# A change to a kernel

A Trainium2 kernel in raw Bass. Each change is traced through the code before it is run; then its result is given, and at the end why.

## The inputs

From the reference program:

~~~python
kernel_name = 'mk_perceiver_d1_seqx_r4_f44c73'
~~~

The reference program's inputs, by name, type and shape:

~~~text
x: float32 [16, 64, 512]
ctx_512: float32 [16, 1601, 128]
L0_xattn_Wq: float32 [512, 512]
L0_xattn_Wkv_expand: float32 [1024, 128]
L0_xattn_Wout: float32 [512, 512]
L0_attn_q_a_w: float32 [192, 512]
L0_attn_q_a_ln_w: float32 [192]
L0_attn_q_b_w: float32 [5120, 192]
L0_attn_kv_a_w: float32 [192, 512]
L0_attn_kv_a_ln_w: float32 [128]
L0_attn_kv_b_w: float32 [5120, 128]
L0_attn_o_w: float32 [512, 1280]
L0_ffn_gate_w: float32 [64, 512]
L0_ffn_gate_up_proj: float32 [64, 512, 384]
L0_ffn_down_proj: float32 [64, 192, 512]
L0_ffn_shared_gate_w: float32 [384, 512]
L0_ffn_shared_up_w: float32 [384, 512]
L0_ffn_shared_down_w: float32 [512, 384]
~~~

## The kernel

This version passes the check below. Parts that the changes do not touch are left out, as marked.

~~~python
from contextlib import ExitStack
import numpy as np
import concourse.bass as bass
from concourse import mybir
B, SQ, D = 16, 64, 512
TOK = B * SQ
P = 128
NT = TOK // P
KD = D // P
XH, XD, XL = 16, 32, 128
MH, DN, DR, DV = 20, 192, 64, 64
QR, KL = 192, 128
E, TOPK, CAP, FI = 64, 6, 128, 192
SI = 2 * FI
H3 = FI // 3
R = 4
ROWS = TOK + CAP
NEG = -1.0e30
FLOOR = -3.0e38
C_ID, C_MASK, C_BEFORE, C_IOTA, C_ONES = 0, 128, 256, 384, 512
C_COS, C_SIN, C_TOK = 640, 704, 768
C_SPARE, C_EPS5, C_EPS6, C_HEAD, C_COLS = 776, 777, 778, 779, 784
def constant_table():
# ... lines 24 to 36 left out
    c[:, C_COS:C_COS + DR] = np.tile(cos, (2, 1))
    c[:, C_SIN:C_SIN + DR] = np.tile(sin, (2, 1))
# ... lines 39 to 44 left out
def attend(units, between):
    o = []
    for u in range(len(units) + 3):
        if u < len(units):
            o.append(("S",) + units[u])
        o.extend(between.get(u, []))
        for lag, kind in ((1, "R"), (2, "T"), (3, "A")):
            if 0 <= u - lag < len(units):
                o.append((kind,) + units[u - lag])
    return o
def job(t, *names):
    return [("job", n, t) for n in names]
def keys(t, *groups):
    return [("K", ("A", g), t) for g in groups]
def second_and_next(t, cross=True, start=True):
    b = [(("B", k), t) for k in range(MH // 4)]
    a = [(("A", k), t + 1) for k in range(XH // 4)]
# ... lines 62 to 93 left out
        o += job(t + 1, "x2T")
    o += job(t, "o2") + [("stat", "ln3", t)]
    o += job(t + 2, "k") + keys(t + 2, 0, 1) if start else job(t, "u01" if cross else "d3")
    if cross:
        o += job(t + 1, "a")
    o.append(("norm", "ln3", t))
    if start:
        o += job(t + 2, "q")
    elif cross:
        o += job(t, "u02")
    return o + job(t, "x3T")
def last_steps(t):
    o = job(t, "gl1", "g10", "gt1") + [("exps", 1, t)] + job(t, "g11", "g12") + [("top", 1, t)] + job(t, "u10", "u11")
    o += [("rank", None, t)] + job(t, "u12", "d4") + [("slots", k, t) for k in range(NT)] + [("turn", None, t)]
    return o + job(t, "d5", "d6", "d7")
def first_steps():
    o = [("stat", "ln1", 0), ("norm", "ln1", 0), ("ctx", "ctx", 0)] + job(0, "v", "k") + keys(0, 0, 1) + job(0, "xT", "q")
    o += [("stat", "ln1", 1), ("norm", "ln1", 1)]
    o += attend([(("A", k), 0) for k in range(XH // 4)],
                {1: keys(0, 2), 2: [("ctx", "ctx", 1)] + keys(0, 3) + job(0, "M0"), 3: job(0, "M1"), 4: job(0, "M2"), 5: job(0, "M3")})
    o += job(0, "M4", "M5", "M6", "M7")
    o += job(1, "xT", "v") + job(0, "o") + [("stat", "ln2", 0), ("norm", "ln2", 0)] + job(0, "x2T", "M8")
    return o + job(1, "k") + keys(1, 0, 1) + job(0, "a") + job(1, "q") + job(0, "M9")
O2_BEGIN = 6
REPEATS = 3
FIRST = first_steps()
LOOP = second_and_next(0) + second_and_next(1)
LAST = second_and_next(6, start=False) + second_and_next(7, cross=False, start=False) + last_steps(7)
ALL = FIRST + [(k, n, t + 2 * i) for i in range(REPEATS) for k, n, t in LOOP] + LAST
NTH = {kind: {(n, t): c for c, (n, t) in enumerate((n, t) for k, n, t in ALL if k == kind)} for kind in ("job", "S")}
PER_LOOP = {kind: sum(k == kind for k, _, _ in LOOP) for kind in ("job", "S")}
NJOBS, NUNITS = len(NTH["job"]), len(NTH["S"])
assert PER_LOOP["job"] % 2 == 0 and PER_LOOP["S"] % 6 == 0
def nth(kind, name, i, t):
    if type(i) is int:
        return NTH[kind][name, t + 2 * i]
    n = [NTH[kind][name, t + 2 * k] - k * PER_LOOP[kind] for k in range(REPEATS)]
    assert min(n) == max(n), (name, t, n)
    return n[0]
def build(nc, x, ctxT, consts, wqT, wkvT, woutT, waT, lnq, lnkv, wqb, wqrT, wkb, wvbT, woT,
          gateT, gate_up, down, sgT, suT, sdT, out):
    fp32, u32 = mybir.dt.float32, mybir.dt.uint32
    ALU, ACT, AX = mybir.AluOpType, mybir.ActivationFunctionType, mybir.AxisListType
    hold = ExitStack()
    with hold:
        x3n_rows = nc.dram_tensor("x3n_rows", [ROWS, D], fp32).ap()
        sums = [nc.dram_tensor(f"sums{k}", [ROWS, D], fp32).ap() for k in range(2)]
        def sb(name, shape, dt=fp32):
            return hold.enter_context(nc.sbuf_tensor(name, shape, dt))
        cst = sb("cst", [P, C_COLS])
# ... lines 144 to 146 left out
        ARENA = 43700
        arena = sb("arena", [P, ARENA])
        used = [0]
        def take(*shape):
            n = int(np.prod(shape))
            v = arena[:, used[0]:used[0] + n]
            used[0] += n
            assert used[0] <= ARENA, used
            if len(shape) == 2:
                v = v.rearrange("p (a b) -> p a b", b=shape[1])
            elif len(shape) == 3:
                v = v.rearrange("p (a b c) -> p a b c", b=shape[1], c=shape[2])
            return v
# ... lines 160 to 174 left out
        mark = used[0]
        wqb0, wqb1, wkb0, wkb1 = take(MH, QR), take(MH, QR), take(MH, KL), take(MH, KL)
        end_attention = used[0]
        used[0] = mark
        WoT, v2, qr, c2T, ql = take(MH // 2, D), take(MH * DV), take(MH // 2, P), take(MH // 2, P), take(MH, P)
        qc0, qc1, klT = take(P), take(P), take(P)
        assert used[0] <= end_attention
        used[0] = 0
        WgT, WsgT, WsuT = take(KD, E), take(KD, SI), take(KD, SI)
        assert used[0] <= dead_at_last_two
        used[0] = dead_at_last_two
        WsdT = take(SI // P, D)
        assert used[0] <= dead_at_last_two + KD * D
        lgT, lg, ex = take(TOK), take(NT, E), take(NT, E)
        top_w, top_i, top_f = take(NT, 8), take(NT, 8).bitcast(u32), take(NT, 8)
        choice, chosen_by = take(NT * TOPK, E), take(NT, E)
        hid_second = take(SI // P, 512)
        assert used[0] <= dead_at_last_tile
        used[0] = dead_at_last_tile
        wgu, wd0, wd1 = take(R, KD, 2 * FI), take(R, D), take(R, D)
        gx, gxT, eo = take(R, D), take(2, D), take(R, D)
        silu_e, hid_e = take(2, 3 * P), take(2, 2 * P)
        idx_w = take(2, E)
        spare = take(E)
        gather_rows, add_rows = take(R).bitcast(u32), take(R).bitcast(u32)
        row_of = take(E).bitcast(u32)
        before, rank_of = take(NT, E), take(NT * TOPK)
        mark = used[0]
        hot = take(NT * TOPK, P)
        used[0] = mark
        scratch = take(NT * TOPK, E)
        used[0] = mark + NT * TOPK * P
        odd_sums = arena[:, used[0]:used[0] + NT * D].rearrange("p (a b) -> p a b", b=D)
        pair = take(NT * TOPK, 2, E)
        LN = ("ln1", "ln2", "ln3")
        stat = small[:, 0:6]
        mv = {n: small[:, 6 + 2 * k:8 + 2 * k] for k, n in enumerate(LN)}
        std = {n: small[:, 12 + k:13 + k] for k, n in enumerate(LN)}
        rstd = {n: small[:, 15 + k:16 + k] for k, n in enumerate(LN)}
        ss, rms, rrms = (small[:, 18 + 2 * k:20 + 2 * k] for k in range(3))
        lnq0, lnq1, lnk = small[:, 26:27], small[:, 27:28], small[:, 28:29]
        mx, nmx, den, rden = (sb(n, [P, 3, 4]) for n in ("mx", "nmx", "den", "rden"))
        mx8, sum8, rsum8 = small[:, 32:40], small[:, 40:48], small[:, 48:56]
        ident, mask = cst[:, C_ID:C_ID + P], cst[:, C_MASK:C_MASK + P]
        eps5, eps6 = cst[:, C_EPS5:C_EPS5 + 1], cst[:, C_EPS6:C_EPS6 + 1]
        def bank_pair(name):
            return [hold.enter_context(nc.psum_tensor(f"{name}{k}", [P, 512], fp32)) for k in range(2)]
        job_bank, s_bank, t_bank, a_bank = (bank_pair(n) for n in ("job_bank", "s_bank", "t_bank", "a_bank"))
        PER = {}
        def sem(name, per=0):
            s = hold.enter_context(nc.semaphore(name))
            PER[name] = per
            return s, name
        def at(s, i, k):
            return i * PER[s[1]] + k
        def tiles(i, t):
            return i * 2 + (t + 1)
        def units(name, i, t, behind=0):
            n = nth("S", name, i, t) + 1 - behind
            return n if type(i) is int else i * PER_LOOP["S"] + n
        def wait_unit(eng, s, name, i, t, behind=0):
            if nth("S", name, i, t) + 1 > behind:
                eng.wait_ge(s[0], units(name, i, t, behind))
# ... lines 238 to 241 left out
        copied = [sem(f"copied{k}") for k in range(2)]
# ... lines 243 to 251 left out
        dve_chain = sem("dve_chain")
        rows_stored = sem("rows_stored")
        rows_gone = sem("rows_gone")
        zeros_stored = sem("zeros_stored")
        def bank_of(i, name, t):
            return job_bank[nth("job", name, i, t) % 2]
        def jobs(i, n):
            return n // 2 + 1 if type(i) is int else i * (PER_LOOP["job"] // 2) + (n // 2 + 1)
        def wait_filled(eng, i, name, t):
            n = nth("job", name, i, t)
            eng.wait_ge(filled[n % 2][0], jobs(i, n))
        def wait_copied(eng, i, *names, free_for=None):
            latest = {}
            if free_for is not None:
                n = nth("job", free_for[0], i, free_for[1]) - 2
                latest[n % 2] = n
            for name, t in names:
                n = nth("job", name, i, t)
                latest[n % 2] = max(n, latest.get(n % 2, n))
            for slot, n in sorted(latest.items()):
                if n >= 0:
                    eng.wait_ge(copied[slot][0], jobs(i, n))
        JOBS_IN = [(NJOBS + 1) // 2, NJOBS // 2]
        def residual(i, t):
            return x_all[:, t] if type(i) is int else x_all[:, bass.ds(i * 2 + t, 1), :].rearrange("p o d -> p (o d)")
        def tokens(i, t):
            return slice(t * P, (t + 1) * P) if type(i) is int else bass.ds(i * (2 * P) + t * P, P)
        def all_steps(eng, do):
            for kind, name, t in FIRST:
                do(0, kind, name, t)
            with eng.Fori(0, REPEATS) as i:
                for kind, name, t in LOOP:
                    do(i, kind, name, t)
            for kind, name, t in LAST:
                do(0, kind, name, t)
        lg_exp, choice_ready = sem("lg_exp"), sem("choice_ready")
        before_ready, pos_filled = sem("before_ready"), sem("pos_filled")
        pair_ready, hot_ready = sem("pair_ready"), sem("hot_ready")
        table_filled, table_copied, table_turned = sem("table_filled"), sem("table_copied"), sem("table_turned")
        rows_known = sem("rows_known")
        pool_chain = sem("pool_chain")
        sums_stored = sem("sums_stored")
        w_loaded = [sem(f"w_loaded{r}", 64) for r in range(R)]
        gx_loaded = [sem(f"gx_loaded{r}", 16) for r in range(R)]
        gx_turned, gxT_copied = sem("gx_turned", R), sem("gxT_copied", R)
        gu_filled, silu_done, hid_ready = sem("gu_filled", R), sem("silu_done", R), sem("hid_ready", R)
        rows_copied = sem("rows_copied")
        eo_filled, eo_ready = sem("eo_filled", R), sem("eo_ready", R)
        added = [sem(f"added{k}", 8 * R) for k in range(2)]
# ... lines 301 to 306 left out
        def _(sp):
            sp.sem_inc(rows_gone[0], 1)
            xt = x.rearrange("(t p) d -> p t d", p=P)
            sp.dma_start(cst[:], consts).then_inc(loaded["consts"][0], 16)
            sp.dma_start(x_all[:, 0], xt[:, 0]).then_inc(loaded["x0"][0], 16)
            sp.dma_start(ctxT_all[:, 0:2 * P], ctxT[:, 0:2 * P]).then_inc(loaded["ctx0"][0], 16)
# ... lines 313 to 332 left out
            def load_expert(i, r):
                e = i * R + r
                sp.dma_start(wgu[:, r], gate_up[bass.ds(e, 1)].rearrange("o (k p) n -> p (o k) n", p=P)).then_inc(w_loaded[r][0], 16)
                rows = down[bass.ds(e, 1)].rearrange("o (f m) n -> m (o f) n", m=3)
                for m in range(3):
                    dst = wd1[0:H3, r] if m == 2 else wd0[m * H3:(m + 1) * H3, r]
                    sp.dma_start(dst, rows[m]).then_inc(w_loaded[r][0], 16)
# ... lines 340 to 382 left out
        def _(pool):
            def stand():
                nc.gpsimd.tensor_tensor(small[:, 61:62], eps5, eps5, ALU.add)
# ... lines 386 to 389 left out
            def step(i, kind, name, t):
# ... lines 391 to 397 left out
                elif kind == "K":
# ... lines 399 to 405 left out
                    nc.gpsimd.tensor_tensor(
                        kz[:, hg % 2], kT[:, hg].unsqueeze(1).to_broadcast([P, 4, P]),
                        cst[:, C_HEAD:C_HEAD + 4].unsqueeze(2).to_broadcast([P, 4, P]), ALU.mult).then_inc(kz_ready[0], 1)
                elif kind == "R":
                    n = nth("S", name, i, t)
                    wait_unit(pool, rden_ready, name, i, t)
                    nc.gpsimd.tensor_tensor(
                        probs[:, n % 3], probs[:, n % 3], rden[:, n % 3, :].unsqueeze(2).to_broadcast([P, 4, P]),
                        ALU.mult).then_inc(norm_done[0], 1)
                elif type(i) is int and (kind, name, t) in (("job", "x3T", NT - 1), ("top", 1, NT - 1)):
                    half = int(kind == "top")
                    if half == 0:
                        wait_copied(pool, 0, ("o2", t), ("x3T", t))
                    pool.wait_ge(choice_ready[0], half + 1)
                    for k in range(half * NT // 2, (half + 1) * NT // 2):
                        of = slice(k * TOPK, (k + 1) * TOPK)
                        nc.gpsimd.tensor_scalar(pair[:, of, 0], choice[:, of], cst[:, C_TOK + k:C_TOK + k + 1], None, ALU.mult)
                        nc.gpsimd.tensor_tensor(pair[:, of, 1], choice[:, of], top_w[:, k, 0:TOPK].unsqueeze(2).to_broadcast([P, TOPK, E]),
                                                ALU.mult).then_inc(pair_ready[0], 1)
            all_steps(pool, step)
            def rows_in_place(dst, e, n):
                nc.gpsimd.tensor_copy(dst, row_of[:, bass.ds(e, 1)]).then_inc(rows_copied[0], 1)
                pool.wait_ge(rows_copied[0], n + 1)
                stand()
            def gather(i, r, n):
                pool.wait_ge(gx_turned[0], i * R + (r + 1 - R))
                rows_in_place(gather_rows[:, r:r + 1], i * R + r, n)
                nc.gpsimd.indirect_dma_start(
                    gx[:, r], None, x3n_rows, bass.IndirectOffsetOnAxis(gather_rows[:, r:r + 1], 0)
                ).then_inc(gx_loaded[r][0], 16)
            def add(i, r, n):
                pool.wait_ge(eo_ready[0], at(eo_ready, i, r + 1))
                rows_in_place(add_rows[:, r:r + 1], i * R + r, n)
                nc.gpsimd.indirect_dma_start(
                    sums[r % 2], bass.IndirectOffsetOnAxis(add_rows[:, r:r + 1], 0), eo[:, r], None,
                    compute_op=ALU.add).then_inc(added[r % 2][0], 16)
            pool.wait_ge(rows_known[0], 1)
            pool.wait_ge(zeros_stored[0], 16 * (2 + ROWS // P))
# ... lines 444 to 448 left out
            pool.wait_ge(sums_stored[0], 32)
            def adds(i, last=False):
                for r in range(R):
                    if not last:
                        gather(i + 1, r, i * 2 * R + 2 * r)
                    if type(i) is not int or i * R + r >= 2:
                        pool.wait_ge(added[r % 2][0], at(added[r % 2], i, 16 * (r // 2)))
                    add(i, r, i * 2 * R + (r if last else 2 * r + 1))
# ... lines 457 to 461 left out
        def _(act):
            act.wait_ge(loaded["consts"][0], 16)
            def step(i, kind, name, t):
                def to(dst, src=None):
                    wait_filled(act, i, name, t)
                    n = nth("job", name, i, t)
                    return nc.scalar.copy(dst, job_bank[n % 2][:, :] if src is None else src).then_inc(copied[n % 2][0], 1)
                def flat(v):
                    return v.rearrange("p a b -> p (a b)")
                if kind == "stat":
                    act.wait_ge(ln_var[name][0], tiles(i, t))
                    nc.scalar.activation(std[name], mv[name][:, 1:2], ACT.Sqrt, bias=eps5).then_inc(ln_std[name][0], 1)
                elif kind == "S":
                    n, scale = nth("S", name, i, t), (float(DN + DR) if name[0] == "B" else float(XD)) ** -0.5
                    wait_unit(act, masked_ready, name, i, t)
                    wait_unit(act, pT_ready, name, i, t, behind=3)
                    for j in range(4):
                        last = nc.scalar.activation(
# ... lines 480 to 482 left out
                elif kind == "A":
                    n, hg = nth("S", name, i, t), name[1]
                    wait_unit(act, av_ready, name, i, t)
                    if name[0] == "B":
                        last = nc.scalar.copy(c2T[:, 2 * hg:2 * hg + 2], a_bank[n % 2][:, 0:2 * P].rearrange("p (a b) -> p a b", b=P))
# ... lines 488 to 490 left out
                elif kind == "job":
                    if name[0] == "M":
                        n, m = nth("job", name, i, t), int(name[1])
                        bank = job_bank[n % 2][:, :].rearrange("p (a b c) -> p a b c", a=2, c=P)
                        wait_filled(act, i, name, t)
                        nc.scalar.copy(M0[:, 2 * m:2 * m + 2], bank[:, 0])
                        nc.scalar.copy(M1[0:QR - P, 2 * m:2 * m + 2], bank[0:QR - P, 1]).then_inc(copied[n % 2][0], 1)
                    elif name == "k":
                        to(flat(kT))
                    elif name == "x2T":
                        to(flat(x2T))
                    elif name == "a":
                        bank = bank_of(i, name, t)
                        wait_filled(act, i, name, t)
                        nc.scalar.activation(junk[:, 0:QR], bank[:, 0:QR], ACT.Square, accum_out=ss[:, 0:1])
                        nc.scalar.activation(junk[:, QR:QR + KL], bank[:, QR:QR + KL], ACT.Square, accum_out=ss[:, 1:2]).then_inc(rms_sum[0], 1)
                        act.wait_ge(rms_sum[0], tiles(i, t))
                        nc.scalar.activation(rms[:, 0:1], ss[:, 0:1], ACT.Sqrt, bias=eps6, scale=1.0 / QR)
                        nc.scalar.activation(rms[:, 1:2], ss[:, 1:2], ACT.Sqrt, bias=eps6, scale=1.0 / KL).then_inc(rms_std[0], 1)
                    elif name[0:2] == "gl":
                        h = int(name[2])
                        to(lgT[0:E, h * 512:(h + 1) * 512], bank_of(i, name, t)[0:E, :])
                    elif name[0] == "g" and name[1] != "t":
                        wait_filled(act, i, name, t)
                        n = nth("job", name, i, t)
                        hid = (hid_first, hid_second)[int(name[1])]
                        nc.scalar.activation(hid[:, int(name[2])], job_bank[n % 2][:, :], ACT.Silu).then_inc(copied[n % 2][0], 1)
                    elif name in ("v2_0", "v2_1"):
                        m = int(name[3])
                        to(v2[:, m * 512:(m + 1) * 512])
                    elif name[0] == "r":
                        m = int(name[1])
                        w = min(4, MH // 2 - 4 * m)
                        to(flat(qr[:, 4 * m:4 * m + w]), bank_of(i, name, t)[:, 0:w * P])
                    elif name[0] == "l" and int(name[1]) % 2 == 0:
                        m = int(name[1])
                        to(flat(ql[:, 4 * m:4 * m + 4]))
                    elif name == "x3T":
                        to(x3nT[:, :, tokens(i, t)], bank_of(i, name, t)[:, :].rearrange("p (k t) -> p k t", t=P))
                elif kind == "exps":
                    of = slice(name * NT // 2, (name + 1) * NT // 2)
                    wait_copied(act, i, (f"gt{name}", t))
                    nc.scalar.activation(ex[:, of], lg[:, of], ACT.Exp).then_inc(lg_exp[0], 1)
                elif kind == "turn":
                    act.wait_ge(table_filled[0], 1)
                    nc.scalar.copy(silu_e[:, 0, 0:P], a_bank[1][:, 0:P]).then_inc(table_copied[0], 1)
            all_steps(act, step)
            def turned(i, r):
                i, r = i + r // R, r % R
                act.wait_ge(gx_turned[0], at(gx_turned, i, r + 1))
                if type(i) is not int or i * R + r >= 2:
                    act.wait_ge(gu_filled[0], i * R + (r - 1))
                nc.scalar.copy(gxT[:, r % 2], t_bank[r % 2][:, :]).then_inc(gxT_copied[0], 1)
            def experts(i):
                for r in range(R):
                    if type(i) is not int or i * R + r + 1 < E:
                        turned(i, r + 1)
                    act.wait_ge(gu_filled[0], at(gu_filled, i, r + 1))
                    if type(i) is not int or i * R + r >= 2:
                        act.wait_ge(hid_ready[0], i * R + (r - 1))
                    nc.scalar.activation(silu_e[0:H3, r % 2], s_bank[r % 2][0:H3, 0:3 * P], ACT.Silu).then_inc(silu_done[0], 1)
            act.wait_ge(table_turned[0], 1)
            turned(0, 0)
            experts(0)
# ... lines 555 to 558 left out
        def _(dve):
            for n in ("consts", "x0"):
                dve.wait_ge(loaded[n][0], 16)
            def links_of(kind, name):
                return 2 if (kind, name) == ("job", "a") else int(kind in ("stat", "norm", "S"))
            links = [0]
            LINKS_PER_LOOP = sum(links_of(k, n) for k, n, _ in LOOP)
            FIRST_LINKS = sum(links_of(k, n) for k, n, _ in FIRST)
            scale_of = {"A": float(XD) ** -0.5, "B": float(DN + DR) ** -0.5}
            def step(i, kind, name, t):
                in_loop = type(i) is not int
                def chained(ins):
                    links[0] += 1
                    ins.then_inc(dve_chain[0], 1)
                    dve.wait_ge(dve_chain[0], i * LINKS_PER_LOOP + links[0] if in_loop else links[0])
                def stand():
                    if in_loop:
                        k = 59 if kind == "S" else 60
                        nc.vector.memset(small[:, k:k + 1], 0.0)
                def to(dst, src=None):
                    wait_filled(dve, i, name, t)
                    n = nth("job", name, i, t)
                    nc.vector.tensor_copy(dst, job_bank[n % 2][:, :] if src is None else src).then_inc(copied[n % 2][0], 1)
                def flat(v):
                    return v.rearrange("p a b -> p (a b)")
# ... lines 584 to 590 left out
                elif kind == "norm":
# ... lines 592 to 596 left out
                    nc.vector.tensor_scalar(dst, residual(i, t), mv[name][:, 0:1], rstd[name],
                                            ALU.subtract, ALU.mult).then_inc(ln_done[name][0], 1)
                elif kind == "S":
                    n = nth("S", name, i, t)
# ... lines 601 to 606 left out
                    chained(last)
                    nc.vector.tensor_scalar(nmx[:, n % 3], mx[:, n % 3], -scale_of[name[0]], None, ALU.mult).then_inc(masked_ready[0], 1)
                elif kind == "R":
                    n = nth("S", name, i, t)
# ... lines 611 to 617 left out
                elif kind == "job":
# ... lines 619 to 623 left out
                    elif name == "xT":
                        to(flat(xnT))
                    elif name == "q":
                        to(flat(qT))
                    elif name[0] == "l" and int(name[1]) % 2 == 1:
                        m = int(name[1])
                        to(flat(ql[:, 4 * m:4 * m + 4]))
                    elif name[0] == "u":
                        hid, m = (hid_first, hid_second)[int(name[1])], int(name[2])
                        wait_copied(dve, i, (f"g{name[1:]}", t))
                        wait_filled(dve, i, name, t)
                        nc.vector.tensor_tensor(hid[:, m], hid[:, m], bank[:, :], ALU.mult).then_inc(copied[slot][0], 1)
                    elif name[0:2] == "gt":
                        h = int(name[2])
                        of = slice(h * NT // 2, (h + 1) * NT // 2)
                        logits = bank[:, 0:NT // 2 * E].rearrange("p (t e) -> p t e", e=E)
                        wait_filled(dve, i, name, t)
                        chained(nc.vector.tensor_reduce(mx8[:, of], logits, AX.X, ALU.max))
                        nc.vector.tensor_tensor(lg[:, of], logits, mx8[:, of].unsqueeze(2).to_broadcast([P, NT // 2, E]),
                                                ALU.subtract).then_inc(copied[slot][0], 1)
                    elif name[0] == "d":
                        m = int(name[1])
                        wait_filled(dve, i, name, t)
                        nc.vector.tensor_tensor(x_all[:, m], x_all[:, m], bank[:, :], ALU.add).then_inc(copied[slot][0], 1)
                    elif name in ("o", "o2"):
                        wait_filled(dve, i, name, t)
                        nc.vector.tensor_tensor(residual(i, t), residual(i, t), bank[:, :], ALU.add).then_inc(copied[slot][0], 1)
                    elif name == "a":
                        kr = bank[:, QR + KL:QR + KL + DR]
# ... lines 653 to 661 left out
                        nc.vector.tensor_scalar(an[:, 0:QR], bank[:, 0:QR], rrms[:, 0:1], None, ALU.mult)
                        nc.vector.tensor_scalar(an[:, QR:QR + KL], bank[:, QR:QR + KL], rrms[:, 1:2], None, ALU.mult).then_inc(copied[slot][0], 1)
                    elif name == "aT":
                        wait_filled(dve, i, name, t)
# ... lines 666 to 668 left out
                        nc.vector.tensor_copy(krz[0:DR, 0], bank[0:DR, 3 * P:4 * P])
                        nc.vector.tensor_copy(krz[DR:2 * DR, 1], bank[DR:2 * DR, 3 * P:4 * P]).then_inc(copied[slot][0], 1)
                elif kind == "top":
                    half = range(name * NT // 2, (name + 1) * NT // 2)
# ... lines 673 to 680 left out
                    for k in half:
                        last = nc.vector.max_index(top_i[:, k], top_w[:, k], lg[:, k])
                    chained(last)
                    chained(nc.vector.tensor_copy(top_f[:, of], top_i[:, of]))
                    for k in half:
                        last = nc.vector.tensor_tensor(
                            choice[:, k * TOPK:(k + 1) * TOPK], cst[:, C_IOTA:C_IOTA + E].unsqueeze(1).to_broadcast([P, TOPK, E]),
                            top_f[:, k, 0:TOPK].unsqueeze(2).to_broadcast([P, TOPK, E]), ALU.is_equal)
                    last.then_inc(choice_ready[0], 1)
                    dve.wait_ge(choice_ready[0], name + 1)
                    chained(nc.vector.tensor_reduce(chosen_by[:, of], choice[:, half.start * TOPK:half.stop * TOPK].rearrange(
                        "p (t k) e -> p t e k", k=TOPK), AX.X, ALU.add))
                    if name == 1:
                        chained(nc.vector.memset(before[:, 0], 0.0))
                        for k in range(1, NT):
                            last = nc.vector.tensor_tensor(before[:, k], before[:, k - 1], chosen_by[:, k - 1], ALU.add)
                            if k < NT - 1:
                                chained(last)
                        last.then_inc(before_ready[0], 1)
                elif kind == "rank":
                    dve.wait_ge(pos_filled[0], 1)
                    for k in range(NT):
                        last = nc.vector.tensor_tensor(
                            scratch[:, k * TOPK:(k + 1) * TOPK], choice[:, k * TOPK:(k + 1) * TOPK],
                            a_bank[0][:, k * E:(k + 1) * E].unsqueeze(1).to_broadcast([P, TOPK, E]), ALU.mult)
                    chained(last)
                    chained(nc.vector.tensor_reduce(rank_of, scratch, AX.X, ALU.add))
                elif kind == "slots":
                    for n in range(name * TOPK, (name + 1) * TOPK):
                        last = nc.vector.tensor_scalar(hot[:, n], cst[:, C_IOTA:C_IOTA + P], rank_of[:, n:n + 1], None, ALU.is_equal)
                    last.then_inc(hot_ready[0], 1)
                elif kind == "turn":
                    dve.wait_ge(table_turned[0], 1)
                    chained(nc.vector.tensor_copy(idx_w.rearrange("p a b -> p (a b)"), a_bank[1][:, P:2 * P]))
                    chained(nc.vector.tensor_scalar(spare, idx_w[:, 0], 0.0, cst[:, C_SPARE:C_SPARE + 1], ALU.is_equal, ALU.mult))
                    nc.vector.scalar_tensor_tensor(row_of, idx_w[:, 0], -1.0, spare, ALU.add, ALU.add).then_inc(rows_known[0], 1)
            for kind, name, t in FIRST:
                if (kind, name, t) == ("stat", "ln1", 1):
                    dve.wait_ge(loaded["x1"][0], 16)
                step(0, kind, name, t)
# ... lines 721 to 730 left out
            def expert(i, r):
                dve.wait_ge(silu_done[0], at(silu_done, i, r + 1))
                dve.wait_ge(eo_filled[0], i * R + max(r - 1, 0) if type(i) is int and i == 0 else i * R + (r - 1))
                g = silu_e[0:H3, r % 2].rearrange("p (m t) -> p m t", t=P)
                u = s_bank[r % 2][H3:2 * H3, 0:3 * P].rearrange("p (m t) -> p m t", t=P)
                nc.vector.tensor_tensor(hid_e[0:H3, r % 2].rearrange("p (m t) -> p m t", t=P), g[:, 0:3:2], u[:, 0:3:2], ALU.mult)
                nc.vector.tensor_tensor(hid_e[H3:2 * H3, r % 2, 0:P], g[:, 1], u[:, 1], ALU.mult).then_inc(hid_ready[0], 1)
            def output(i, r):
                dve.wait_ge(eo_filled[0], at(eo_filled, i, r + 1))
                if not (type(i) is int and i == 0):
                    dve.wait_ge(added[r % 2][0], at(added[r % 2], i, 16 * (r // 2 + 1 - R // 2)))
                e = i * R + r
                w = idx_w[:, 1, bass.ds(e, 1)] if type(i) is not int else idx_w[:, 1, e:e + 1]
                nc.vector.tensor_scalar(eo[:, r], job_bank[r % 2][:, :], w, None, ALU.mult).then_inc(eo_ready[0], 1)
            for r in range(R):
                expert(0, r)
# ... lines 747 to 753 left out
            for t in range(NT):
                dve.wait_ge(even_loaded[t // (NT // 2)][0], 16)
                dve.wait_ge(odd_loaded[t][0], 16)
                nc.vector.tensor_tensor(x_all[:, t], x_all[:, t], odd_sums[:, t], ALU.add).then_inc(out_ready[0], 1)
        @block.tensor
        def _(pe):
            mm = nc.tensor.matmul
            met = set()
            def loads(*names):
                for n in names:
                    if n not in met:
                        met.add(n)
                        pe.wait_ge(loaded[n][0], 16 * (4 if n[:3] == "qkb" else 1))
            def job(i, name, t):
                n = nth("job", name, i, t)
                bank, slot = job_bank[n % 2], n % 2
                def ready(*names):
                    wait_copied(pe, i, *((m, t) for m in names), free_for=(name, t))
                if name[0] == "M":
# ... lines 773 to 810 left out
                    ready("x2T")
                    for k in range(KD):
                        last = mm(bank[:, 0:QR + KL + DR], x2T[:, k], WaT[:, k], start=k == 0, stop=k == KD - 1)
                elif name == "aT":
                    ready("a")
                    for c, (f, w) in enumerate(((0, P), (P, QR - P), (QR, KL), (QR + KL, 2 * DR))):
                        last = nc.tensor.transpose(bank[0:w, c * P:(c + 1) * P], an[:, f:f + w], ident)
                elif name[0:2] == "v2":
                    f = 512 * int(name[3])
                    w = min(512, MH * DV - f)
                    ready("aT")
                    last = mm(bank[:, 0:w], klT, WvbT[:, f:f + w], start=True, stop=True)
                elif name[0] == "r":
                    ready("aT")
                    for m in range(4 * int(name[1]), min(4 * int(name[1]) + 4, MH // 2)):
                        o = bank[:, m % 4 * P:(m % 4 + 1) * P]
                        mm(o, WqrT0[:, m * P:(m + 1) * P], qc0, start=True, stop=False)
                        last = mm(o, WqrT1[0:QR - P, m * P:(m + 1) * P], qc1[0:QR - P], start=False, stop=True)
                elif name[0] == "l":
                    ready("aT")
                    for j in range(4):
                        h, o = 4 * int(name[1]) + j, bank[:, j * P:(j + 1) * P]
                        mm(o, M0[:, h], qc0, start=True, stop=False)
                        last = mm(o, M1[0:QR - P, h], qc1[0:QR - P], start=False, stop=True)
                elif name == "o2":
                    wait_unit(pe, av_copied, ("B", MH // 4 - 1), i, t)
                    for k in range(O2_BEGIN, MH // 2):
                        last = mm(bank[:, :], c2T[:, k], WoT[:, k], start=False, stop=k == MH // 2 - 1)
                elif name[0:2] == "gl":
                    loads("gate")
                    h = int(name[2])
                    ready(*(("x3T",) if h == 1 else ()))
                    for k in range(KD):
                        last = mm(bank[0:E, :], WgT[:, k], x3nT[:, k, h * 512:(h + 1) * 512], start=k == 0, stop=k == KD - 1)
                elif name[0:2] == "gt":
                    h = int(name[2])
                    ready(f"gl{h}")
                    for k in range(NT // 2):
                        last = nc.tensor.transpose(bank[:, k * E:(k + 1) * E], lgT[0:E, h * 512 + k * P:h * 512 + (k + 1) * P], cst[0:E, C_ID:C_ID + E])
                elif name[0] in "gu":
                    loads("sg", "su")
                    ready()
                    h, m, w = int(name[1]), int(name[2]), WsgT if name[0] == "g" else WsuT
                    for k in range(KD):
                        last = mm(bank[:, :], w[:, k, m * P:(m + 1) * P], x3nT[:, k, h * 512:(h + 1) * 512], start=k == 0, stop=k == KD - 1)
                elif name[0] == "d":
                    loads("sd")
                    h, m = divmod(int(name[1]), NT // 2)
                    if m == 0:
                        wait_copied(pe, i, *((f"u{h}{k}", NT - 2 + h) for k in range(SI // P)))
                    ready()
                    for k in range(SI // P):
                        last = mm(bank[:, :], (hid_first, hid_second)[h][:, k, m * P:(m + 1) * P], WsdT[:, k], start=k == 0, stop=k == SI // P - 1)
                last.then_inc(filled[slot][0], 1)
            def step(i, kind, name, t):
                if kind == "job":
# ... lines 867 to 895 left out
                elif kind == "A":
# ... lines 897 to 900 left out
                        wait_copied(pe, i, ("v", t))
                    elif which == "B" and hg % 2 == 0:
                        wait_copied(pe, i, (f"v2_{hg // 2}", t))
                    for j in range(4):
                        h = 4 * hg + j
                        if which == "B":
                            o = a_bank[n % 2][DV * (j % 2):DV * (j % 2) + DV, j // 2 * P:j // 2 * P + P]
                            last = mm(o, v2[:, h * DV:(h + 1) * DV], probsT[:, n % 2, j], start=True, stop=True)
                        else:
                            last = mm(a_bank[n % 2][XD * j:XD * (j + 1), 0:P], v[:, t % 2, h * XD:(h + 1) * XD],
                                      probsT[:, n % 2, j], start=True, stop=True)
                    last.then_inc(av_ready[0], 1)
                elif kind == "rank":
                    pe.wait_ge(before_ready[0], 1)
                    pe.wait_ge(av_copied[0], NUNITS)
                    mm(a_bank[0][:, :], cst[:, C_BEFORE:C_BEFORE + P], chosen_by.rearrange("p t e -> p (t e)"), start=True, stop=False)
                    mm(a_bank[0][:, :], cst[:, C_ONES:C_ONES + P], before.rearrange("p t e -> p (t e)"), start=False, stop=True).then_inc(pos_filled[0], 1)
                elif kind == "slots":
                    pe.wait_ge(pair_ready[0], name + 1)
                    pe.wait_ge(hot_ready[0], name + 1)
                    for n in range(name * TOPK, (name + 1) * TOPK):
                        last = mm(a_bank[1][:, 0:P], pair[:, n].rearrange("p a e -> p (a e)"), hot[:, n], start=n == 0, stop=n == NT * TOPK - 1)
                    if name == NT - 1:
                        last.then_inc(table_filled[0], 1)
                elif kind == "turn":
                    pe.wait_ge(table_copied[0], 1)
                    nc.tensor.transpose(a_bank[1][:, P:2 * P], silu_e[:, 0, 0:P], ident).then_inc(table_turned[0], 1)
            pe.wait_ge(loaded["consts"][0], 16)
            for kind, name, t in FIRST:
                step(0, kind, name, t)
# ... lines 931 to 935 left out
            for kind, name, t in LAST:
                step(0, kind, name, t)
            def turn(i, r):
                i, r = i + r // R, r % R
                pe.wait_ge(gx_loaded[r][0], at(gx_loaded[r], i, 16))
                if type(i) is not int or i * R + r >= 2:
                    pe.wait_ge(gxT_copied[0], i * R + (r - 1))
                for k in range(KD):
                    last = nc.tensor.transpose(t_bank[r % 2][:, k * P:(k + 1) * P], gx[:, r, k * P:(k + 1) * P], ident)
                last.then_inc(gx_turned[0], 1)
            def gate_and_up(i, r):
                pe.wait_ge(w_loaded[r][0], at(w_loaded[r], i, 64))
                pe.wait_ge(gxT_copied[0], at(gxT_copied, i, r + 1))
                if type(i) is not int or i * R + r >= 2:
                    pe.wait_ge(hid_ready[0], i * R + (r - 1))
                w = wgu[:, r].rearrange("p k (f m) -> p k m f", m=3)
                for m in range(3):
                    for k in range(KD):
                        last = mm(s_bank[r % 2][:, m * P:(m + 1) * P], w[:, k, m],
                                  gxT[:, r % 2, k * P:(k + 1) * P], start=k == 0, stop=k == KD - 1)
                last.then_inc(gu_filled[0], 1)
            def down_product(i, r):
                if r < 0:
                    i, r = i - 1, r + R
                pe.wait_ge(hid_ready[0], at(hid_ready, i, r + 1))
                if type(i) is not int or i * R + r >= 2:
                    pe.wait_ge(eo_ready[0], i * R + (r - 1))
                mm(job_bank[r % 2][:, :], hid_e[:, r % 2, 0:P], wd0[:, r], start=True, stop=False)
                mm(job_bank[r % 2][:, :], hid_e[0:H3, r % 2, P:2 * P], wd1[0:H3, r], start=False, stop=True).then_inc(eo_filled[0], 1)
            def experts(i):
                for r in range(R):
                    if type(i) is not int or i * R + r + 1 < E:
                        turn(i, r + 1)
                    gate_and_up(i, r)
                    if type(i) is not int or i * R + r > 0:
                        down_product(i, r - 1)
            for k in range(2):
                pe.wait_ge(copied[k][0], JOBS_IN[k])
            pe.wait_ge(rows_known[0], 1)
            turn(0, 0)
# ... lines 976 to 980 left out
def kernel(x, ctx_512, L0_xattn_Wq, L0_xattn_Wkv_expand, L0_xattn_Wout, L0_attn_q_a_w, L0_attn_q_a_ln_w,
# ... lines 982 to 1003 left out
    aps = [nc.dram_tensor(k, v.shape, mybir.dt.from_np(v.dtype), kind="ExternalInput").ap() for k, v in arrays.items()]
    out = nc.dram_tensor("out", (TOK, D), mybir.dt.float32, kind="ExternalOutput").ap()
# ... lines 1006 to 1009 left out
~~~

## The check

Each version is built for the chip and then run in the instruction-level simulator with its race detector on. The run must end, and the outputs must be finite and agree with the reference within bounds. A version can fail by a data race, a semaphore race, a deadlock, NaN or inf, wrong values, a read of memory that it has not written, or a refusal by the build. The simulator fills memory that was never written with NaN and refuses most reads of bytes that still belong to an earlier tile.

## Change 1, to the kernel above

~~~diff
--- before.py
+++ after.py
@@ -103,8 +103,13 @@
         o += job(t, "u02")
     return o + job(t, "x3T")
 def last_steps(t):
-    o = job(t, "gl1", "g10", "gt1") + [("exps", 1, t)] + job(t, "g11", "g12") + [("top", 1, t)] + job(t, "u10", "u11")
-    o += [("rank", None, t)] + job(t, "u12", "d4") + [("slots", k, t) for k in range(NT)] + [("turn", None, t)]
+    def slots(*of):
+        return [("slots", k, t) for k in of]
+    def hot(*of):
+        return [("hot", k, t) for k in of]
+    o = job(t, "rk0", "gl1") + hot(0, 1, 2, 3) + job(t, "g10", "gt1") + [("exps", 1, t)] + job(t, "g11", "g12") + slots(0, 1)
+    o += [("top", 1, t)] + job(t, "u10") + slots(2, 3) + job(t, "rk1", "u11") + hot(4, 5) + job(t, "u12", "d4")
+    o += slots(4) + hot(6) + slots(5) + hot(7) + slots(6, 7) + [("turn", None, t)]
     return o + job(t, "d5", "d6", "d7")
 def first_steps():
     o = [("stat", "ln1", 0), ("norm", "ln1", 0), ("ctx", "ctx", 0)] + job(0, "v", "k") + keys(0, 0, 1) + job(0, "xT", "q")
@@ -185,11 +190,15 @@
         used[0] = dead_at_last_two
         WsdT = take(SI // P, D)
         assert used[0] <= dead_at_last_two + KD * D
-        lgT, lg, ex = take(TOK), take(NT, E), take(NT, E)
+        lgT, lg, ex = take(TOK // 2), take(NT, E), take(NT, E)
         top_w, top_i, top_f = take(NT, 8), take(NT, 8).bitcast(u32), take(NT, 8)
         choice, chosen_by = take(NT * TOPK, E), take(NT, E)
+        before, rank_of = take(NT, E), take(NT * TOPK)
+        mark = used[0]
         hid_second = take(SI // P, 512)
         assert used[0] <= dead_at_last_tile
+        used[0] = mark
+        picked_first = take(NT // 2 * TOPK, E)
         used[0] = dead_at_last_tile
         wgu, wd0, wd1 = take(R, KD, 2 * FI), take(R, D), take(R, D)
         gx, gxT, eo = take(R, D), take(2, D), take(R, D)
@@ -198,11 +207,10 @@
         spare = take(E)
         gather_rows, add_rows = take(R).bitcast(u32), take(R).bitcast(u32)
         row_of = take(E).bitcast(u32)
-        before, rank_of = take(NT, E), take(NT * TOPK)
         mark = used[0]
         hot = take(NT * TOPK, P)
-        used[0] = mark
-        scratch = take(NT * TOPK, E)
+        used[0] = mark + NT // 2 * TOPK * P
+        picked_second = take(NT // 2 * TOPK, E)
         used[0] = mark + NT * TOPK * P
         odd_sums = arena[:, used[0]:used[0] + NT * D].rearrange("p (a b) -> p a b", b=D)
         pair = take(NT * TOPK, 2, E)
@@ -285,7 +293,7 @@
             for kind, name, t in LAST:
                 do(0, kind, name, t)
         lg_exp, choice_ready = sem("lg_exp"), sem("choice_ready")
-        before_ready, pos_filled = sem("before_ready"), sem("pos_filled")
+        before_ready = sem("before_ready")
         pair_ready, hot_ready = sem("pair_ready"), sem("hot_ready")
         table_filled, table_copied, table_turned = sem("table_filled"), sem("table_copied"), sem("table_turned")
         rows_known = sem("rows_known")
@@ -509,7 +517,7 @@
                         nc.scalar.activation(rms[:, 1:2], ss[:, 1:2], ACT.Sqrt, bias=eps6, scale=1.0 / KL).then_inc(rms_std[0], 1)
                     elif name[0:2] == "gl":
                         h = int(name[2])
-                        to(lgT[0:E, h * 512:(h + 1) * 512], bank_of(i, name, t)[0:E, :])
+                        to(lgT[0:E], bank_of(i, name, t)[0:E, :])
                     elif name[0] == "g" and name[1] != "t":
                         wait_filled(act, i, name, t)
                         n = nth("job", name, i, t)
@@ -518,7 +526,7 @@
                     elif name in ("v2_0", "v2_1"):
                         m = int(name[3])
                         to(v2[:, m * 512:(m + 1) * 512])
-                    elif name[0] == "r":
+                    elif name[0] == "r" and name[1] != "k":
                         m = int(name[1])
                         w = min(4, MH // 2 - 4 * m)
                         to(flat(qr[:, 4 * m:4 * m + w]), bank_of(i, name, t)[:, 0:w * P])
@@ -633,6 +641,19 @@
                         wait_copied(dve, i, (f"g{name[1:]}", t))
                         wait_filled(dve, i, name, t)
                         nc.vector.tensor_tensor(hid[:, m], hid[:, m], bank[:, :], ALU.mult).then_inc(copied[slot][0], 1)
+                    elif name[0:2] == "rk":
+                        h = int(name[2])
+                        picked = (picked_first, picked_second)[h]
+                        wait_filled(dve, i, name, t)
+                        for k in range(NT // 2):
+                            n = h * NT // 2 + k
+                            last = nc.vector.tensor_tensor(
+                                picked[:, k * TOPK:(k + 1) * TOPK], choice[:, n * TOPK:(n + 1) * TOPK],
+                                bank[:, k * E:(k + 1) * E].unsqueeze(1).to_broadcast([P, TOPK, E]), ALU.mult)
+                        last.then_inc(copied[slot][0], 1)
+                        wait_copied(dve, i, (name, t))
+                        n = NT // 2 * TOPK
+                        chained(nc.vector.tensor_reduce(rank_of[:, h * n:(h + 1) * n], picked, AX.X, ALU.add))
                     elif name[0:2] == "gt":
                         h = int(name[2])
                         of = slice(h * NT // 2, (h + 1) * NT // 2)
@@ -690,22 +711,13 @@
                     dve.wait_ge(choice_ready[0], name + 1)
                     chained(nc.vector.tensor_reduce(chosen_by[:, of], choice[:, half.start * TOPK:half.stop * TOPK].rearrange(
                         "p (t k) e -> p t e k", k=TOPK), AX.X, ALU.add))
-                    if name == 1:
-                        chained(nc.vector.memset(before[:, 0], 0.0))
-                        for k in range(1, NT):
-                            last = nc.vector.tensor_tensor(before[:, k], before[:, k - 1], chosen_by[:, k - 1], ALU.add)
-                            if k < NT - 1:
-                                chained(last)
-                        last.then_inc(before_ready[0], 1)
-                elif kind == "rank":
-                    dve.wait_ge(pos_filled[0], 1)
-                    for k in range(NT):
-                        last = nc.vector.tensor_tensor(
-                            scratch[:, k * TOPK:(k + 1) * TOPK], choice[:, k * TOPK:(k + 1) * TOPK],
-                            a_bank[0][:, k * E:(k + 1) * E].unsqueeze(1).to_broadcast([P, TOPK, E]), ALU.mult)
-                    chained(last)
-                    chained(nc.vector.tensor_reduce(rank_of, scratch, AX.X, ALU.add))
-                elif kind == "slots":
+                    for k in half:
+                        last = nc.vector.memset(before[:, 0], 0.0) if k == 0 else nc.vector.tensor_tensor(
+                            before[:, k], before[:, k - 1], chosen_by[:, k - 1], ALU.add)
+                        if k < half.stop - 1:
+                            chained(last)
+                    last.then_inc(before_ready[0], 1)
+                elif kind == "hot":
                     for n in range(name * TOPK, (name + 1) * TOPK):
                         last = nc.vector.tensor_scalar(hot[:, n], cst[:, C_IOTA:C_IOTA + P], rank_of[:, n:n + 1], None, ALU.is_equal)
                     last.then_inc(hot_ready[0], 1)
@@ -820,7 +832,7 @@
                     w = min(512, MH * DV - f)
                     ready("aT")
                     last = mm(bank[:, 0:w], klT, WvbT[:, f:f + w], start=True, stop=True)
-                elif name[0] == "r":
+                elif name[0] == "r" and name[1] != "k":
                     ready("aT")
                     for m in range(4 * int(name[1]), min(4 * int(name[1]) + 4, MH // 2)):
                         o = bank[:, m % 4 * P:(m % 4 + 1) * P]
@@ -846,7 +858,15 @@
                     h = int(name[2])
                     ready(f"gl{h}")
                     for k in range(NT // 2):
-                        last = nc.tensor.transpose(bank[:, k * E:(k + 1) * E], lgT[0:E, h * 512 + k * P:h * 512 + (k + 1) * P], cst[0:E, C_ID:C_ID + E])
+                        last = nc.tensor.transpose(bank[:, k * E:(k + 1) * E], lgT[0:E, k * P:(k + 1) * P], cst[0:E, C_ID:C_ID + E])
+                elif name[0:2] == "rk":
+                    ready()
+                    h = int(name[2])
+                    pe.wait_ge(before_ready[0], h + 1)
+                    of = slice(h * NT // 2, (h + 1) * NT // 2)
+                    o = bank[:, 0:NT // 2 * E]
+                    mm(o, cst[:, C_BEFORE:C_BEFORE + P], chosen_by[:, of].rearrange("p t e -> p (t e)"), start=True, stop=False)
+                    last = mm(o, cst[:, C_ONES:C_ONES + P], before[:, of].rearrange("p t e -> p (t e)"), start=False, stop=True)
                 elif name[0] in "gu":
                     loads("sg", "su")
                     ready()
@@ -910,12 +930,8 @@
                             last = mm(a_bank[n % 2][XD * j:XD * (j + 1), 0:P], v[:, t % 2, h * XD:(h + 1) * XD],
                                       probsT[:, n % 2, j], start=True, stop=True)
                     last.then_inc(av_ready[0], 1)
-                elif kind == "rank":
-                    pe.wait_ge(before_ready[0], 1)
+                elif kind == "slots":
                     pe.wait_ge(av_copied[0], NUNITS)
-                    mm(a_bank[0][:, :], cst[:, C_BEFORE:C_BEFORE + P], chosen_by.rearrange("p t e -> p (t e)"), start=True, stop=False)
-                    mm(a_bank[0][:, :], cst[:, C_ONES:C_ONES + P], before.rearrange("p t e -> p (t e)"), start=False, stop=True).then_inc(pos_filled[0], 1)
-                elif kind == "slots":
                     pe.wait_ge(pair_ready[0], name + 1)
                     pe.wait_ge(hot_ready[0], name + 1)
                     for n in range(name * TOPK, (name + 1) * TOPK):
~~~

### Trace

1. Hunks in order.
   - `last_steps`: new order with jobs `rk0`, `rk1`, kind `hot`; kind `rank` gone.
   - Arena: `lgT` 1024 to 512 columns; `before`, `rank_of` move ahead of `hid_second`; `picked_first` is taken from the same `mark` as `hid_second`; `scratch` becomes `picked_second` inside `hot`.
   - Semaphores: `pos_filled` removed.
   - ACT: `gl` writes `lgT[0:E]`; the `r` branch excludes `rk`.
   - DVE: an `rk` branch; `before` built per half; `slots` becomes `hot`.
   - PE: `r` excludes `rk`; `gt` reads the small `lgT`; an `rk` job uses a job bank; `rank` removed; `slots` takes the `av_copied` wait.

2. Job numbering. Let `rk0` be job n. Then `gl1` is n+1, `g10` n+2, `gt1` n+3, since `hot` is not a job. `rk0` and `g10` share a slot. `NTH`, `NJOBS` and `JOBS_IN` are derived from `ALL`, so the two extra jobs are counted.

3. Does `rk1` or `rk0` fall into another branch? On ACT and PE, `name[0] == "r" and name[1] != "k"` excludes them, and the DVE branch is explicit. The head of the DVE job branch, lines 619 to 623, is left out; `bank` and `slot` are used by neighbouring branches in the same way.

4. `lgT` reuse. ACT writes logits of half 1 over half 0 after `wait_filled` of `gl1`. PE issues `gt0` earlier (its place is in left-out lines of `second_and_next`, but it must feed `("exps", 0)` and `top` 0). The Trainium skill's TensorE page says matmuls start and complete in program order, and a transpose is a matmul in transpose mode, so `gl1`'s increment follows `gt0`'s reads of `lgT`. That closes. The `gt1` slice `lgT[0:E, k * P:(k + 1) * P]`, k to 3, ends at 512, in bounds.

5. `before` by halves. Half 0: k=0 memset, k=1..3 adds, chained for k<3; k=3 increments `before_ready` to 1. Half 1: k=4 reads `before[:, 3]`, written without a chain link. Is that read ordered? PE's `rk0` waits `before_ready` >= 1, and DVE's `rk0` does `wait_filled`, before `top` 1 on DVE. So the write is complete by then. `chosen_by[:, 3]` is from a chained reduce. Half 1 ends with `before_ready` 2, which `rk1` waits for.

6. `rk` product on PE. `ready()` waits job n-2's copy, so the bank is free. The output is 4·64 = 256 columns; start on the first matmul, accumulation on the second, one group in the bank. `before` and `chosen_by` slices are 4×64 contiguous. Legal.

7. `hot` and `picked_second`. `picked_second` starts at 24·128 = 3072 words past `mark` and runs 1536 words to 4608, which is `hot[:, 24..35]`, that is, `hot` 4 and 5. `hot` 0 to 3 covers 0..23, disjoint. DVE `rk1` multiplies, waits its own `copied`, and the reduce is chained before `hot(4, 5)`; the overwrite is ordered. `slots` 0..3 on PE read disjoint columns.

8. Early write of `hot`. DVE writes it after `rk0`. DVE itself did `o2` after `wait_filled`, so PE's reads of `c2T` and `WoT` in that job have finished. Other uses of the region are fixed partly in left-out lines; nothing printed shows a conflict.

9. `picked_first`. Size: NT//2·TOPK·E = 4·6·64 = 1536. `hid_second` has SI // P = 3 planes of 512, also 1536, from the same start. So `hid_second[:, 0]` is exactly `picked_first`'s first 512 words. Who orders the two? DVE in `rk0`:
   `last.then_inc(copied[slot][0], 1)` fires on the last multiply; then `wait_copied(dve, i, (name, t))`; then `chained(nc.vector.tensor_reduce(rank_of[...], picked, AX.X, ALU.add))` reads all 1536 words. The reduce increments only `dve_chain`, which only DVE waits on.
   ACT in `g10`: `nc.scalar.activation(hid[:, int(name[2])], ...)` writes `hid_second[:, 0]` after `wait_filled(act, ...)`.

10. Does filling `g10` imply the reduce? PE in `g10` calls `ready()`, whose `free_for` gives n+2-2 = n: it waits `copied` of `rk0`. That is met by the multiplies, before the reduce completes. `gl1` waits for `x3T` and job n-1, not for `rk0` at all. ACT's preceding `gl1` copy waits only for `filled` of `gl1`.

11. Could a later DVE event stand between? After the reduce DVE runs `hot` 0..3, incrementing `hot_ready`; PE waits for that first in `slots(0, 1)`, which comes after `g10`, `gt1`, `g11`, `g12`. `gt1`'s DVE copy gates ACT's `exps`, which comes after ACT's `g10`. So no path leads from the reduce to ACT's write of `hid_second[:, 0]`.

12. And the multiplies against that write? They are ordered by `copied` through PE to `filled`. Only the reduce's read is open. In time, the four `g10` matmuls probably outlast a reduce of 1536 elements, so values may come out right; but nothing synchronises them and engines run independently. For planes 1 and 2: `g12` is job n+5 and waits job n+3, `gt1`, whose DVE copy follows the chained reduce, so plane 2 is ordered. `g11` is n+4 and waits `g10`, but ACT runs `exps` first, which waits `gt1`'s copy; plane 1 is ordered too. Only plane 0 is open.

13. Remaining places. Removed waits: `pos_filled` is replaced by `filled`; `av_copied` >= NUNITS stands before the first `slots` matmul into `a_bank[1]`. `slots` 0, 1 need `pair_ready` 2 and `hot_ready` 2: Pool's first half follows `x3T` and `choice_ready` 1, and DVE's `hot` follows `rk0`. `slots` 2, 3 need 4 and 4, also available. `rk1` needs `top` 1, which precedes `u10` on DVE. No cycle. The arena below `dead_at_last_tile` changes by -512 + 512 + 48 = +48 words; its limit is in left-out lines.

14. Weighing: layout, legality and progress hold on the printed lines. The one fault is ACT's `g10` write of `hid_second[:, 0]` against DVE's reduce of `picked_first`, unordered on every schedule, which a race detector should report. The forecast is a data race.

Verdict before the run: it fails with a data race (chance of passing: 8 in 100).

### Result

The version failed with a data race.

~~~text
RaceCondition: Single-core race (core 0)
WRITE(arena) without proper synchronization with prior op READ(arena) which is DVE instruction #1181, but this WRITE is only synchronized with DVE instructions through #1180.
Prior Instruction I-2406 : DVE TensorReduce wait:S[copied0]>=96 out=[dt.float32@arena_set+11584:[[43700, 128], [1, 24]]] in=[dt.float32@arena_set+11632:[[43700, 128], [64, 24], [1, 64]]] op=AluOpType.add axis=AxisListType.X  update:S[dve_chain]++1
Current Instruction I-1354 : ACT Activation wait:S[filled0]>=97 out=[dt.float32@arena_set+11632:[[43700, 128], [1, 512]]] in=[dt.float32@job_bank0_set:[[512, 128], [1, 512]], 0, 1, 0] func=ActivationFunctionType.Silu  update:S[copied0]++1
~~~

## Trying a fix

Steps 9 to 12 found this: DVE #1181 is the reduce reading 24 × 64 words from 11632, `picked_first`; ACT writes 512 of them in `g10`. `copied0` fires at multiply #1180. Moving that increment onto the reduce orders ACT through PE's existing wait, without another semaphore.

~~~diff
--- before.py
+++ after.py
@@ -651,8 +651,8 @@
                                 picked[:, k * TOPK:(k + 1) * TOPK], choice[:, n * TOPK:(n + 1) * TOPK],
                                 bank[:, k * E:(k + 1) * E].unsqueeze(1).to_broadcast([P, TOPK, E]), ALU.mult)
-                        last.then_inc(copied[slot][0], 1)
+                        chained(last)
+                        n = NT // 2 * TOPK
+                        nc.vector.tensor_reduce(rank_of[:, h * n:(h + 1) * n], picked, AX.X, ALU.add).then_inc(copied[slot][0], 1)
                         wait_copied(dve, i, (name, t))
-                        n = NT // 2 * TOPK
-                        chained(nc.vector.tensor_reduce(rank_of[:, h * n:(h + 1) * n], picked, AX.X, ALU.add))
                     elif name[0:2] == "gt":
                         h = int(name[2])
~~~

PE's `g10` now waits for the reduce before filling the bank ACT waits on. `chained(last)` protects the reduce's input, and `wait_copied` protects `rank_of` before `hot`. Each `rk` job still makes one chain increment and one `copied` increment, so counts and progress hold. No space changes. The remaining risk is a conflict the first race hid, likely in the early `hot` writes or the moved `before`, whose neighbours are partly left out. Chance of passing: 88 in 100.

The patched version passed the check.

The pass confirms that nothing reported lay behind the race; the patched version was not run on a chip. The patch cures the fault but adds more order than needed: PE's `g10` matmuls, which need only a bank that the multiplies have finished reading, now wait for the reduce as well. The moved increment also serves `rk1`, where `chained` already ordered the reduce before `hot(4, 5)`, so PE's `u12` gives up the same overlap.

## Why change 1 failed

The deciding rule comes from code and message: a semaphore raised by the multiplies does not cover a later read of what they wrote. The increment of the reduce went to `dve_chain`, on which ACT does not wait.

Before the change `scratch` lay inside `hot`, apart from `hid_second`, so ACT's write met none of its bytes.

The Trainium skill's page "Trainium Architecture — The Big Picture" calls unsynchronised concurrent access to the same memory a real hazard, so a chip could get wrong ranks; no run on a chip is shown.

The trace in hindsight. Steps 9 and 10 decided it, and both hold: the two buffers share one start, and `copied` of `rk0` was met before the reduce ended. Step 11 rightly found no later path from DVE to ACT.

In step 12, "probably outlast" is an untimed guess. Steps 3, 4, 8 and 13 lean partly on left-out lines.

The patched version swaps the two increments, so that the reduce raises `copied` and the last multiply `dve_chain`, and passes, which leaves no reported fault on planes 1 and 2, the early `hot` writes or the 48 extra words. No second fault was named.

To carry over. When a change overlays a scratch buffer on one that another engine writes, check that the semaphore freeing the bytes is raised after the last read of the scratch, not by the instruction that filled it.
